# A change to a kernel

A Trainium2 kernel in raw Bass. Each change is traced through the code before it is run; then its result is given, and at the end why.

## The inputs

The reference program's inputs, by name, type and shape:

~~~text
x: float32 [12500, 16]
src: int32 [412500]
dst: int32 [412500]
edge_attr_8: float32 [412500, 8]
edge_weight1: float32 [412500, 1]
L0_gnn_edge_w: float32 [3, 8, 256]
L0_gnn_edge_b: float32 [3, 256]
L0_gnn_root_w: float32 [3, 16, 16]
L0_gnn_root_b: float32 [3, 16]
L0_gnn_bn_gamma: float32 [2, 16]
L0_gnn_bn_beta: float32 [2, 16]
L0_gnn_pred_w: float32 [16, 16]
L0_gnn_pred_b: float32 [16]
L1_gnn_W: float32 [16, 16]
L1_gnn_b: float32 [16]
~~~

## The kernel

This version passes the check below. Parts that the changes do not touch are left out, as marked.

~~~python
import numpy as np
# ... lines 2 to 8 stand in the diff
P = 128
N, D, EF, E, LAYERS = 12500, 16, 8, 412500, 3
FB = EF + 1
ROW = FB * D
NB = -(-N // P)
NPAD = NB * P
LAST = N - (NB - 1) * P
T = 26
CHUNKS = 124
STREAM = T * CHUNKS
EPAD = P * STREAM
SLOTS = 2
GB = 7
# ... lines 22 to 31 stand in the diff
def build(nc, io):
    ctx = ExitStack()
    def sb(name, shape, dt=F32):
        return ctx.enter_context(nc.sbuf_tensor(name, shape, dt))
    def sem(name):
        return Count(ctx.enter_context(nc.semaphore(name)))
    def slots(make, name, *a):
        return [make(f"{name}{s}", *a) for s in range(SLOTS)]
    with ctx:
# ... lines 41 to 46 stand in the diff
        dst = sb("dst", [P, STREAM], I32)
        same = sb("same", [P, STREAM])
        x = sb("x_res", [P, NB, D])
        h = sb("h", [P, NB, D])
        agg = sb("agg", [P, NB, D])
        root = sb("root", [P, NB, D])
        tmp = sb("tmp", [P, NB, D])
        ident = sb("ident", [P, P])
# ... lines 55 to 60 stand in the diff
        gamma = sb("gamma", [P, LAYERS - 1, D])
        beta = sb("beta", [P, LAYERS - 1, D])
        ends_i = sb("ends_i", [P, NB], I32)
        has = sb("has", [P, NB])
        cnt = sb("cnt", [P, NB])
        cum = sb("cum", [P, NB])
        tot = sb("tot", [P, NB])
# ... lines 68 to 73 stand in the diff
        head_lo = sb("head_lo", [P, P])
        head_hi = sb("head_hi", [P, NB])
        head_lo_i = sb("head_lo_i", [P, 2], I32)
        row_i = sb("row_i", [D, 3, P], I32)
# ... lines 78 to 81 left out
        carry = sb("carry", [P, D + 1])
        carry_hi = sb("carry_hi", [P, NB, D])
        idx = slots(sb, "idx", [P, T], I32)
        G = slots(sb, "gathered", [P, T, ROW])
# ... lines 86 to 101 stand in the diff
        s_free = slots(sem, "s_free")
        s_idx = slots(sem, "s_idx")
        s_run = slots(sem, "s_run")
        s_runfree = slots(sem, "s_runfree")
        s_step = sem("s_step")
        s_hot = slots(sem, "s_hot")
        s_hotfree = slots(sem, "s_hotfree")
        s_hs = slots(sem, "s_hs")
        s_tr = slots(sem, "s_tr")
        s_hT = slots(sem, "s_hT")
# ... lines 112 to 117 stand in the diff
        s_tab = sem("s_tab")
        s_out = sem("s_out")
        tick = {e: sem(f"s_tick_{e}") for e in ("pool", "act", "dve", "pe", "sp")}
        programs = {e: [] for e in ("sync", "gpsimd", "scalar", "vector", "tensor")}
        def on(engine):
            return programs[engine].append
        def gate(eng, who, s, value):
            eng.wait_ge(s.sem, value)
            eng.sem_inc(tick[who].sem, 1)
        def bump(s, n=1):
            s.n += n
            return s.n
# ... lines 130 to 136 stand in the diff
                e.dma_start(tile[tuple(slice(None) for _ in shape)], ap).then_inc(s_in.sem, 16)
        on("sync")(sync_start)
        bump(s_in, 16 * len(loads))
        IN_ALL = s_in.n
        def step(e, ins):
            ins.then_inc(s_step.sem, 1)
            s_step.n += 1
            e.wait_ge(s_step.sem, s_step.n)
        def tt(e, out, a, b, op):
            return e.tensor_tensor(out, a, b, op)
        INIT_ALL = 3 + 2 * SLOTS
        def vector_start(e):
            e.memset(ones[:, :], 1.0).then_inc(s_init.sem, 1)
            e.memset(zeros[:, :], 0.0).then_inc(s_init.sem, 1)
            for s in range(SLOTS):
                e.memset(hs[s][:, :], 1.0).then_inc(s_init.sem, 1)
                e.memset(run[s][:, :, :], 0.0).then_inc(s_init.sem, 1)
                e.memset(G[s][:, 0, 0:1], 0.0).then_inc(s_free[s].sem, 1)
            e.memset(carry[:, D:D + 1], 1.0).then_inc(s_init.sem, 1)
            e.wait_ge(s_in.sem, IN_ALL)
            e.wait_ge(s_init.sem, INIT_ALL)
# ... lines 158 to 170 left out
            step(e, e.tensor_scalar(head_hi[:, :], lanes[:, 0:NB], edge_m[:, 1:2], None, ALU.is_equal))
            rf, rpl, rpf = (row_i[:, k, :] for k in range(3))
            tt(e, row_m[:, 0, :], rf, rpl, ALU.is_equal)
            step(e, tt(e, row_m[:, 1, :], rpf, rpl, ALU.is_equal))
# ... lines 175 to 181 stand in the diff
                    e.sem_inc(c.sem, 1)
            on(engine)(f)
            for c in counts:
                c.n = 1
# ... lines 186 to 192 stand in the diff
        def spread(t):
            return t.unsqueeze(2).to_broadcast([P, NB, D])
        def norm_relu():
# ... lines 196 to 199 left out
            def vec(e):
                step(e, e.tensor_reduce(stat[:, :], x[:, :, :], AX.X, ALU.add))
                step(e, e.tensor_scalar(stat[:, :], stat[:, :], 1.0 / D, None, ALU.mult))
                step(e, tt(e, h[:, :, :], x[:, :, :], spread(stat[:, :]), ALU.subtract))
                step(e, tt(e, tmp[:, :, :], h[:, :, :], h[:, :, :], ALU.mult))
                step(e, e.tensor_reduce(stat2[:, :], tmp[:, :, :], AX.X, ALU.add))
                e.tensor_scalar(stat2[:, :], stat2[:, :], 1.0 / D, LN_EPS, ALU.mult,
                                ALU.add).then_inc(s_v.sem, 1)
                e.wait_ge(s_a.sem, a0 + 1)
                step(e, e.reciprocal(stat2[:, :], stat[:, :]))
                step(e, tt(e, tmp[:, :, :], h[:, :, :], spread(stat2[:, :]), ALU.mult))
                step(e, e.tensor_scalar(h[:, :, :], tmp[:, :, :], 0.0, None, ALU.max))
            on("vector")(vec)
            def act(e):
                e.wait_ge(s_v.sem, v0)
                e.activation(stat[:, :], stat2[:, :], ACT.Sqrt).then_inc(s_a.sem, 1)
            on("scalar")(act)
# ... lines 217 to 223 stand in the diff
                 dict(hs=s_hs, tr=s_tr, hT=s_hT, mm=s_mm, rows=s_rows, rf=s_rowsfree).items()}
            per_bank = 512 // width if width * GB > 512 else GB
            pieces = [(k, min(per_bank, GB - k)) for k in range(0, GB, per_bank)]
            store_sems = slots(sem, f"s_store{len(programs['sync'])}_") if store else None
            def act(e):
                e.wait_ge(s_v.sem, v_ready)
                with e.Fori(0, GROUPS // SLOTS) as i:
                    for s in range(SLOTS):
                        gate(e, "act", s_tr[s], i + b["tr"][s])
                        hf = h[:, :, :].rearrange("p b d -> p (b d)")
                        e.copy(hs[s][:, 0:GB * D],
                               hf[:, bass.ds((i * SLOTS + s) * GB * D, GB * D)]).then_inc(s_hs[s].sem, 1)
                    for s in range(SLOTS):
                        gate(e, "act", s_tr[s], i + b["tr"][s] + 1)
                        gate(e, "act", s_mm[s], i + b["mm"][s])
                        e.copy(hT[s][:, :], pT[s][0:GB * D + 1, 0:P]).then_inc(s_hT[s].sem, 1)
            on("scalar")(act)
            def pe(e):
                if wait_weights is not None:
                    e.wait_ge(wait_weights[0].sem, wait_weights[1])
                with e.Fori(0, GROUPS // SLOTS) as i:
                    for s in range(SLOTS):
                        gate(e, "pe", s_hs[s], i + b["hs"][s] + 1)
                        e.transpose(pT[s][0:GB * D + 1, 0:P], hs[s][:, :], ident[:, :]).then_inc(s_tr[s].sem, 1)
                    for s in range(SLOTS):
                        gate(e, "pe", s_hT[s], i + b["hT"][s] + 1)
                        gate(e, "pe", s_rows[s], i + b["rows"][s])
                        for n, (k, m) in enumerate(pieces):
                            ins = e.matmul(pY[s][:, n, 0:m * width], hT[s][:, :],
                                           weights[:, k * width:(k + m) * width], start=True, stop=True)
                        ins.then_inc(s_mm[s].sem, 1)
            on("tensor")(pe)
            def vec(e):
                with e.Fori(0, GROUPS // SLOTS) as i:
                    for s in range(SLOTS):
                        gate(e, "dve", s_mm[s], i + b["mm"][s] + 1)
                        if store:
                            gate(e, "dve", s_rowsfree[s], i + b["rf"][s])
                        for n, (k, m) in enumerate(pieces):
                            ps = pY[s][:, n, 0:m * width].rearrange("p (b c) -> p b c", c=width)
                            ins = out_fn(e, s, ps, i * SLOTS + s, k, m)
                        ins.then_inc(s_rows[s].sem, 1)
            on("vector")(vec)
            it = GROUPS // SLOTS
            if store:
                def sp(e):
                    with e.Fori(0, it) as i:
# ... lines 271 to 274 left out
                        for s in range(SLOTS):
                            gate(e, "sp", store_sems[s], i * 16 + 16)
                            e.sem_inc(s_rowsfree[s].sem, 1)
                    e.sem_inc(s_tab.sem, 1)
                on("sync")(sp)
                bump(s_tab)
# ... lines 281 to 287 stand in the diff
                for c, v in ready.get("act", ()):
                    e.wait_ge(c.sem, v)
# ... lines 290 to 297 stand in the diff
                    e.wait_ge(c.sem, v)
                with e.Fori(0, iters) as i:
                    for s in range(SLOTS):
                        gate(e, "pool", s_idx[s], i + b_idx[s] + 1)
                        for t in range(steps):
                            e.indirect_dma_start(
                                out=G[s][:, t, 0:width], out_offset=None, in_=table[:, :],
# ... lines 305 to 409 stand in the diff
            return v
        def node_ends():
            p0, v0 = s_p.n, s_v.n
            hf = [c.n for c in s_hotfree]
            bump(s_p)
            bump(s_v, 2)
            def vec1(e):
                for s in range(SLOTS):
                    e.wait_ge(s_hotfree[s].sem, hf[s])
                e.tensor_copy(cnt[:, :], pC[:, 0:NB]).then_inc(s_v.sem, 1)
                e.wait_ge(s_p.sem, p0 + 1)
# ... lines 421 to 426 left out
                e.tensor_copy(ends_i[:, :], cum[:, :]).then_inc(s_v.sem, 1)
            on("vector")(vec1)
            def pe(e):
                e.wait_ge(s_v.sem, v0 + 1)
                e.matmul(pC[:, NB:2 * NB], ones[:, :], cnt[:, :], start=True, stop=True)
                e.matmul(pC[:, 2 * NB:3 * NB], upper[:, :], cnt[:, :], start=True, stop=True
                         ).then_inc(s_p.sem, 1)
            on("tensor")(pe)
            return v0 + 2
        def nodes(name, is_max, ends_ready):
# ... lines 437 to 442 left out
            def vec_carry(e):
                e.wait_ge(s_run[(CHUNKS - 1) % SLOTS].sem, run_v)
                e.tensor_copy(state[:, :], run_last[:, T - 1, :]).then_inc(s_v.sem, 1)
                e.wait_ge(s_p.sem, p0 + 1)
# ... lines 447 to 456 left out
                e.memset(sink[:, :], 0.0).then_inc(s_v.sem, 1)
                e.wait_ge(s_p.sem, p0 + 2)
                step(e, e.tensor_copy(carry[:, 0:D], pT[1][:, 0:D]))
                e.tensor_tensor(carry_hi[:, :, :], head_hi[:, :].unsqueeze(2).to_broadcast([P, NB, D]),
                                carry[:, 0:D].unsqueeze(1).to_broadcast([P, NB, D]),
                                ALU.mult).then_inc(s_v.sem, 1)
            on("vector")(vec_carry)
            rows_b = [c.n for c in s_rows]
            def pe(e):
                e.wait_ge(s_v.sem, v0 + 1)
                e.transpose(pT[0][0:D, 0:P], state[:, :], ident[:, :]).then_inc(s_p.sem, 1)
                e.wait_ge(s_v.sem, v0 + 2)
                e.transpose(pT[1][:, 0:D], carry_row[:, :], ident[0:D, 0:D]).then_inc(s_p.sem, 1)
                e.wait_ge(s_v.sem, v0 + 3)
                for s in range(SLOTS):
                    e.wait_ge(s_rows[s].sem, rows_b[s])
                flat = carry_hi[:, :, :].rearrange("p b d -> p (b d)")
                w = NB * D // 4
                for k in range(4):
                    e.matmul(pY[k // 2][:, k % 2, 0:w], head_lo[:, :], flat[:, k * w:(k + 1) * w],
                             start=True, stop=True)
# ... lines 478 to 492 stand in the diff
                w = NB * D // 4
                if is_max:
                    step(e, e.tensor_scalar(stat[:, :], pY[0][:, 2, 0:NB], BIG, -BIG, ALU.mult, ALU.add))
                    for k in range(4):
                        ins = e.tensor_copy(tflat[:, k * w:(k + 1) * w], pY[k // 2][:, k % 2, 0:w])
# ... lines 498 to 500 left out
                else:
                    for k in range(4):
                        ins = tt(e, tflat[:, k * w:(k + 1) * w], flat[:, k * w:(k + 1) * w],
# ... lines 504 to 507 left out
        def batch_norm(layer):
# ... lines 509 to 517 left out
            def vec(e):
                step(e, tt(e, agg[:, :, :], agg[:, :, :], root[:, :, :], ALU.add))
                pads_to_zero(e, agg)
                e.tensor_reduce(bn[:, 0, :], agg[:, :, :].rearrange(per_feature), AX.X, ALU.add
                                ).then_inc(s_v.sem, 1)
                e.wait_ge(s_p.sem, p0 + 1)
# ... lines 524 to 527 left out
                e.tensor_reduce(bn[:, 0, :], tmp[:, :, :].rearrange(per_feature), AX.X, ALU.add
                                ).then_inc(s_v.sem, 1)
                e.wait_ge(s_p.sem, p0 + 2)
                e.tensor_scalar(bn[:, 1, :], pT[0][:, 0:D], 1.0 / N, BN_EPS, ALU.mult, ALU.add
                                ).then_inc(s_v.sem, 1)
# ... lines 533 to 539 left out
            def pe(e):
                for k in range(2):
                    e.wait_ge(s_v.sem, v0 + 1 + k)
                    e.matmul(pT[0][:, 0:D], ones[:, :], bn[:, 0, :], start=True, stop=True
                             ).then_inc(s_p.sem, 1)
            on("tensor")(pe)
            def act(e):
                e.wait_ge(s_v.sem, v0 + 3)
                e.activation(bn[:, 2, :], bn[:, 1, :], ACT.Sqrt).then_inc(s_a.sem, 1)
            on("scalar")(act)
            publish_h()
        norm_relu()
# ... lines 552 to 562 stand in the diff
            def conv_out(e, s, ps, g, k, m):
                e.tensor_copy(rows[s][:, k:k + m, :], ps[:, :, 0:ROW])
# ... lines 565 to 574 stand in the diff
            if layer < LAYERS - 1:
                batch_norm(layer)
            else:
# ... lines 578 to 587 left out
        all_rows = [c.n for c in s_rows]
        def order_x(e):
            for s in range(SLOTS):
                e.wait_ge(s_rows[s].sem, all_rows[s])
# ... lines 592 to 597 stand in the diff
            e.dma_start(max_table.rearrange("(b p) c -> p b c", p=P), h[:, :, :]).then_inc(max_stored.sem, 16)
        on("sync")(store_h)
# ... lines 600 to 606 stand in the diff
        on("vector")(take_agg)
        publish_h()
        node_product(lin_w[:, 1, :], D, residual_out, False)
        done = [c.n for c in s_rows]
        def write_out(e):
            for s in range(SLOTS):
                e.wait_ge(s_rows[s].sem, done[s])
            e.dma_start(io["out"], x[:, :, :]).then_inc(s_out.sem, 16)
# ... lines 615 to 627 left out
def kernel(**inputs):
    import concourse.bacc as _bacc
    from concourse.bass_utils import run_bass_kernel_spmd as _run
    def streams(a, fill):
        a = np.asarray(a).reshape(E, -1)
        out = np.full((EPAD, a.shape[1]), fill, a.dtype)
        out[:E] = a
        return out.reshape(P, -1)
# ... lines 636 to 642 left out
    dst = streams(f["dst"], NPAD - 1)
# ... lines 644 to 649 left out
    conv_w = []
    for layer in range(LAYERS):
# ... lines 652 to 658 left out
    order = np.arange(P)
    arrays = {
        "src": streams(f["src"], 0), "dst": dst, "attr": streams(f["edge_attr_8"], 0),
        "weight": streams(f["edge_weight1"], 0),
# ... lines 663 to 668 stand in the diff
        "gamma": np.broadcast_to(f["L0_gnn_bn_gamma"], (P, LAYERS - 1, D)),
        "beta": np.broadcast_to(f["L0_gnn_bn_beta"], (P, LAYERS - 1, D)),
        "borders": np.stack([first, last, prev_last, next_first], axis=1),
# ... lines 672 to 675 left out
    io = {k[3:]: nc.dram_tensor(k, v.shape, mybir.dt.from_np(v.dtype), kind="ExternalInput").ap()
          for k, v in arrays.items()}
    io["out"] = nc.dram_tensor("out", (P, NB, D), F32, kind="ExternalOutput").ap()
    build(nc, io)
    got = _run(nc, [arrays], core_ids=[0]).results[0]["out"]
    return np.asarray(got).transpose(1, 0, 2).reshape(NPAD, D)[:N]
~~~

## The check

Each version is built for the chip and then run in the instruction-level simulator with its race detector on. The run must end, and the outputs must be finite and agree with the reference within bounds. A version can fail by a data race, a semaphore race, a deadlock, NaN or inf, wrong values, a read of memory that it has not written, or a refusal by the build. The simulator fills memory that was never written with NaN and refuses most reads of bytes that still belong to an earlier tile. The race detector takes semaphore waits and drains, with what follows from them, as order. Queue order serves between TensorE's matmuls and transposes, except in the row-tile case below; on another engine it does not order a compute instruction's write after an earlier compute instruction's read, whatever the distance. It also counts as data races, when nothing orders them, two engines on one PSUM bank and 32-partition quadrant, reads included; two matmuls from different row tiles of one tiling mode into one bank and quadrant; and two Pool instructions in which different Q7 cores both read or both write the same 16 partitions, the cores being counted from each operand's start partition. A wait on an engine's compute instruction covers its earlier compute instructions. Most reads of SBUF or PSUM bytes last written under another tensor's name are refused, padding included.

## Change 1, to the kernel above

~~~diff
--- before.py
+++ after.py
@@ -2,7 +2,7 @@
 import concourse.bass as bass
 from concourse import mybir
 from contextlib import ExitStack
-F32, BF16, I32 = mybir.dt.float32, mybir.dt.bfloat16, mybir.dt.int32
+F32, BF16, F16, I32 = mybir.dt.float32, mybir.dt.bfloat16, mybir.dt.float16, mybir.dt.int32
 ALU = mybir.AluOpType
 ACT = mybir.ActivationFunctionType
 AX = mybir.AxisListType
@@ -22,10 +22,16 @@
 GROUPS = NB // GB
 CW = ROW + D
 PER_BANK = 512 // CW
+TP = 7
+TG = T - TP
+QUARTERS = 4
+FARS = -(-NB // QUARTERS)
+PE_EDGES = TP * P
+FAR = 2.0 ** 126
 BIG = 1.5e38
 LN_EPS = BN_EPS = 1e-5
 assert EPAD >= E and E > (P - 1) * STREAM and GROUPS * GB == NB and GROUPS % SLOTS == 0
-assert CHUNKS % SLOTS == 0
+assert CHUNKS % SLOTS == 0 and CHUNKS <= P and TP == GB and FARS * D <= 512
 class Count:
     def __init__(self, sem):
         self.sem, self.n = sem, 0
@@ -41,6 +47,8 @@
         conv_table = nc.dram_tensor("conv_table", (NPAD, ROW), F32, kind="Internal").ap()
         max_table = nc.dram_tensor("max_table", (NPAD, D), F32, kind="Internal").ap()
         scanned = nc.dram_tensor("scanned", (EPAD, D), F32, kind="Internal").ap()
+        key_rows = nc.dram_tensor("key_rows", (CHUNKS, PE_EDGES), F16, kind="Internal").ap()
+        far_rows = nc.dram_tensor("far_rows", (CHUNKS, PE_EDGES), F16, kind="Internal").ap()
         conv_rows = conv_table.rearrange("(b p) c -> p b c", p=P)
         scanned_rows = scanned.rearrange("(p t) c -> p (t c)", p=P)
         src = sb("src", [P, STREAM], I32)
@@ -55,6 +63,7 @@
         upper = sb("upper", [P, P])
         ones = sb("ones", [P, P])
         lanes = sb("lanes", [P, P])
+        lanes_b = sb("lanes_b", [P, P], BF16)
         real = sb("real", [P, 1])
         conv_w = sb("conv_w", [GB * D + 1, GB * CW])
         lin_w = sb("lin_w", [GB * D + 1, 2, GB * D])
@@ -68,6 +77,7 @@
         stat = sb("stat", [P, NB])
         stat2 = sb("stat2", [P, NB])
         bn = sb("bn", [P, 4, D])
+        sink = sb("sink", [P, 1])
         zeros = sb("zeros", [P, P], BF16)
         edge_i = sb("edge_i", [P, 4], I32)
         edge_m = sb("edge_m", [P, 6])
@@ -86,16 +96,29 @@
         attr = slots(sb, "attr", [P, T, EF])
         msg = sb("msg", [P, T, D])
         run = slots(sb, "run", [P, T, D])
-        dst_lo = slots(sb, "dst_lo", [P, T], I32)
-        dst_hi = slots(sb, "dst_hi", [P, T], I32)
+        dst_i = slots(sb, "dst_i", [P, 2, T], I32)
+        dst_b = slots(sb, "dst_b", [P, 2, T], BF16)
         hot_lo = slots(sb, "hot_lo", [P, T, P], BF16)
         hot_hi = slots(sb, "hot_hi", [P, T, NB], BF16)
+        parts = [sb(f"part{k}", [P, FARS * QUARTERS, D], BF16) for k in range(3)]
+        quarter_lane = sb("quarter_lane", [P, QUARTERS])
+        far_mask = sb("far_mask", [FARS, FARS, D], BF16)
+        keys = slots(sb, "keys", [P, PE_EDGES], F16)
+        fars = slots(sb, "fars", [FARS, PE_EDGES], F16)
+        hot_key = slots(sb, "hot_key", [P, QUARTERS, PE_EDGES], BF16)
+        not_far = slots(sb, "not_far", [FARS, PE_EDGES], BF16)
+        xe = slots(sb, "xe", [P, TP * D])
+        xeT = sb("xeT", [TP * D, P])
+        pe_src = sb("pe_src", [CHUNKS, PE_EDGES], I32)
+        pe_tmp = sb("pe_tmp", [CHUNKS, PE_EDGES], I32)
         hs = slots(sb, "hs", [P, GB * D + 1])
         hT = slots(sb, "hT", [GB * D + 1, P])
         rows = slots(sb, "rows", [P, GB, ROW])
         pT = [ctx.enter_context(nc.psum_tensor(f"pT{s}", [P, 512], F32)) for s in range(SLOTS)]
         pY = [ctx.enter_context(nc.psum_tensor(f"pY{s}", [P, 3, 512], F32)) for s in range(SLOTS)]
         pC = pT[1]
+        pE = pY[0]
+        pG = [pY[1][:, k, 0:FARS * D] for k in range(2)]
         s_in = sem("s_in")
         s_w = sem("s_w")
         s_init = sem("s_init")
@@ -112,6 +135,14 @@
         s_mm = slots(sem, "s_mm")
         s_rows = slots(sem, "s_rows")
         s_rowsfree = slots(sem, "s_rowsfree")
+        s_keys = sem("s_keys")
+        s_hotk = slots(sem, "s_hotk")
+        s_gath = sem("s_gath")
+        s_pick = sem("s_pick")
+        s_xt = sem("s_xt")
+        s_xeT = sem("s_xeT")
+        s_prod = sem("s_prod")
+        s_rowsG = slots(sem, "s_rowsG")
         s_v = sem("s_v")
         s_p = sem("s_p")
         s_a = sem("s_a")
@@ -130,7 +161,8 @@
         loads = [(src, io["src"]), (dst, io["dst"]), (x, io["x"]), (ident, io["ident"]),
                  (upper, io["upper"]), (lanes, io["lanes"]), (real, io["real"]),
                  (lin_w, io["lin_w"]), (gamma, io["gamma"]), (beta, io["beta"]),
-                 (edge_i, io["borders"]), (row_i, io["borders_row"]), (conv_w, io["conv_w"][0])]
+                 (edge_i, io["borders"]), (pe_src, io["pe_src"]),
+                 (quarter_lane, io["quarter_lane"]), (far_mask, io["far_mask"]), (row_i, io["borders_row"]), (conv_w, io["conv_w"][0])]
         def sync_start(e):
             for tile, ap in loads:
                 shape = list(tile.shape)
@@ -175,7 +207,22 @@
             step(e, tt(e, row_m[:, 2, :], row_m[:, 0, :], row_m[:, 1, :], ALU.mult))
             e.tensor_scalar(row_m[:, 3, :], row_m[:, 0, :], BIG, -BIG, ALU.mult, ALU.add)
             step(e, e.tensor_scalar(row_m[:, 4, :], row_m[:, 2, :], BIG, -BIG, ALU.mult, ALU.add))
+            e.tensor_copy(lanes_b[:, :], lanes[:, :])
+            for part in parts:
+                e.memset(part[:, NB:FARS * QUARTERS, :], 0.0)
+            step(e, e.tensor_scalar(pe_tmp[:, :], pe_src[:, :], QUARTERS * P - 1, None, ALU.bitwise_and))
+            step(e, e.tensor_copy(keys[0][0:CHUNKS, :], pe_tmp[:, :]))
+            step(e, e.tensor_scalar(pe_tmp[:, :], pe_src[:, :], 9, None, ALU.logical_shift_right))
+            e.tensor_copy(keys[1][0:CHUNKS, :], pe_tmp[:, :]).then_inc(s_v.sem, 1)
         on("vector")(vector_start)
+        bump(s_v)
+        def sync_keys(e):
+            e.wait_ge(s_v.sem, 1)
+            for ap, half in ((key_rows, keys[0]), (far_rows, keys[1])):
+                e.dma_start(ap, half[0:CHUNKS, :]).then_inc(s_keys.sem, 16)
+            e.wait_ge(s_keys.sem, 32)
+        on("sync")(sync_keys)
+        assert QUARTERS * P == 1 << 9
         def credits(name, engine, counts):
             def f(e):
                 for c in counts:
@@ -186,7 +233,10 @@
         for c in s_free:
             c.n = 1
         credits("sp", "sync", s_runfree + s_rowsfree)
-        credits("pe", "tensor", s_tr + s_mm + s_hotfree)
+        credits("pe", "tensor", s_tr + s_mm + s_hotfree + [s_prod])
+        credits("act", "scalar", s_rowsG)
+        credits("dve", "vector", [s_pick, s_pick])
+        s_pick.n = 2
         credits("dve", "vector", s_rows)
         for c in s_rows:
             c.n = 1
@@ -217,7 +267,7 @@
             publish_h()
         def publish_h():
             bump(s_v)
-            on("vector")(lambda e: e.tensor_copy(tmp[:, 0, 0:1], h[:, 0, 0:1]).then_inc(s_v.sem, 1))
+            on("vector")(lambda e: e.memset(sink[:, :], 0.0).then_inc(s_v.sem, 1))
         def node_product(weights, width, out_fn, store, wait_weights=None):
             v_ready = s_v.n
             b = {k: [c.n for c in cs] for k, cs in
@@ -281,7 +331,7 @@
             for cs in (s_hs, s_tr, s_hT, s_mm, s_rows) + ((s_rowsfree,) if store else ()):
                 for c in cs:
                     bump(c, it)
-        def gather(name, indices, ready, table, width, steps, iters, vec_chunk, extra_ready=None):
+        def gather(name, indices, ready, table, width, steps, stride, iters, vec_chunk=None, act_after=None):
             got = slots(sem, f"s_got_{name}")
             b_free, b_idx = [c.n for c in s_free], [c.n for c in s_idx]
             def act(e):
@@ -290,8 +340,10 @@
                 with e.Fori(0, iters) as i:
                     for s in range(SLOTS):
                         gate(e, "act", s_free[s], i + b_free[s])
-                        e.copy(idx[s][:, 0:steps], indices[:, bass.ds((i * SLOTS + s) * steps, steps)]
+                        e.copy(idx[s][:, 0:steps], indices[:, bass.ds((i * SLOTS + s) * stride, steps)]
                                ).then_inc(s_idx[s].sem, 1)
+                        if act_after is not None:
+                            act_after(e, i, s)
             on("scalar")(act)
             def pool(e):
                 for c, v in ready.get("pool", ()):
@@ -305,105 +357,274 @@
                                 in_offset=bass.IndirectOffsetOnAxis(ap=idx[s][:, t:t + 1], axis=0)
                             ).then_inc(got[s].sem, 16)
             on("gpsimd")(pool)
-            def vec(e):
-                base = s_step.n
-                per = [0]
-                def chain(ins):
-                    ins.then_inc(s_step.sem, 1)
-                    per[0] += 1
-                    return per[0]
-                with e.Fori(0, iters) as i:
-                    PER = vec_chunk.steps * SLOTS
-                    def order(ins):
-                        k = chain(ins)
-                        gate(e, "dve", s_step, base + i * PER + k)
-                    for s in range(SLOTS):
-                        gate(e, "dve", got[s], (i + 1) * (16 * steps))
-                        vec_chunk(e, i, s, order)
-                    assert per[0] == PER, (per[0], PER)
-                s_step.n += PER * iters
-            on("vector")(vec)
+            if vec_chunk is not None:
+                def vec(e):
+                    with e.Fori(0, iters) as i:
+                        for s in range(SLOTS):
+                            gate(e, "dve", got[s], (i + 1) * (16 * steps))
+                            vec_chunk(e, i, s)
+                on("vector")(vec)
             for c in s_free + s_idx:
                 bump(c, iters)
-        def edges(name, table, width, attr_dram, attr_width, ready, is_max, count):
+            return got
+        def edges(name, table, width, attr_dram, attr_width, ready, is_max, count, v_parts):
             iters = CHUNKS // SLOTS
-            b_free, b_run, b_rf = ([c.n for c in cs] for cs in (s_free, s_run, s_runfree))
-            b_hot, b_hf = ([c.n for c in cs] for cs in (s_hot, s_hotfree))
+            b_free, b_run, b_rf, b_hot, b_hf, b_hotk, b_rg = (
+                [c.n for c in cs] for cs in (s_free, s_run, s_runfree, s_hot, s_hotfree, s_hotk, s_rowsG))
+            b_gath, b_pick, b_xt, b_xeT, b_prod = (c.n for c in (s_gath, s_pick, s_xt, s_xeT, s_prod))
             loaded = slots(sem, f"s_attr_{name}")
+            keyed = slots(sem, f"s_keyed_{name}")
             stored = slots(sem, f"s_stored_{name}")
+            HEAD = 3
+            def load_keys(e, n, s):
+                e.dma_start(keys[s][:, :], key_rows[bass.ds(n, 1), :].to_broadcast([P, PE_EDGES])
+                            ).then_inc(keyed[s].sem, 16)
+                e.dma_start(fars[s][:, :], far_rows[bass.ds(n, 1), :].to_broadcast([FARS, PE_EDGES])
+                            ).then_inc(keyed[s].sem, 16)
+            def sp_pair(e, i, more_keys):
+                for s in range(SLOTS):
+                    gate(e, "sp", s_free[s], i + b_free[s])
+                    e.dma_start(attr[s][:, :, 0:attr_width].rearrange("p t f -> p (t f)")
+                                if attr_width == EF else attr1[s],
+                                attr_dram[:, bass.ds((i * SLOTS + s) * T * attr_width, T * attr_width)]
+                                ).then_inc(loaded[s].sem, 16)
+                    if more_keys:
+                        gate(e, "sp", s_hotk[s], i + b_hotk[s] + 1)
+                        load_keys(e, i * SLOTS + s + SLOTS, s)
+                for s in range(SLOTS):
+                    gate(e, "sp", s_run[s], i + b_run[s] + 1)
+                    e.dma_start(scanned_rows[:, bass.ds((i * SLOTS + s) * T * D, T * D)],
+                                run[s][:, :, :].rearrange("p t d -> p (t d)")).then_inc(stored[s].sem, 16)
+                for s in range(SLOTS):
+                    gate(e, "sp", stored[s], i * 16 + 16)
+                    e.sem_inc(s_runfree[s].sem, 1)
             def sp(e):
-                with e.Fori(0, iters) as i:
-                    for s in range(SLOTS):
-                        gate(e, "sp", s_free[s], i + b_free[s])
-                        e.dma_start(attr[s][:, :, 0:attr_width].rearrange("p t f -> p (t f)")
-                                    if attr_width == EF else attr1[s],
-                                    attr_dram[:, bass.ds((i * SLOTS + s) * T * attr_width, T * attr_width)]
-                                    ).then_inc(loaded[s].sem, 16)
-                    for s in range(SLOTS):
-                        gate(e, "sp", s_run[s], i + b_run[s] + 1)
-                        e.dma_start(scanned_rows[:, bass.ds((i * SLOTS + s) * T * D, T * D)],
-                                    run[s][:, :, :].rearrange("p t d -> p (t d)")).then_inc(stored[s].sem, 16)
-                    for s in range(SLOTS):
-                        gate(e, "sp", stored[s], i * 16 + 16)
-                        e.sem_inc(s_runfree[s].sem, 1)
+                for s in range(SLOTS):
+                    if b_hotk[s]:
+                        e.wait_ge(s_hotk[s].sem, b_hotk[s])
+                    load_keys(e, s, s)
+                with e.Fori(0, iters - 1) as i:
+                    sp_pair(e, i, True)
+                sp_pair(e, iters - 1, False)
                 e.sem_inc(s_tab.sem, 1)
             on("sync")(sp)
             bump(s_tab)
-            def chunk(e, i, s, order):
-                c = i * SLOTS + s
+            def after(i, s):
+                return (i, 1) if s == 0 else (i + 1, 0)
+            def pe_step(e, i, s, j):
+                g = s * TP + j
+                bank = g % 2
+                gate(e, "pe", s_pick, i * (SLOTS * TP) + (b_pick + g - 1))
+                for q in range(QUARTERS):
+                    for k, part in enumerate(parts):
+                        view = part[:, :, :].rearrange("p (r q) d -> p q r d", q=QUARTERS)[:, q]
+                        e.matmul(pG[bank], hot_key[s][:, q, j * P:(j + 1) * P], view,
+                                 start=(q == 0 and k == 0), stop=False)
+                e.matmul(pG[bank], not_far[s][:, j * P:(j + 1) * P], far_mask[:, :, :],
+                         start=False, stop=True).then_inc(s_gath.sem, 1)
+            def pe_body(e, i, s, more, counted):
+                o = 1 - s
+                ni, ns = after(i, s)
+                n = i * SLOTS + s
+                for j in range(HEAD, TP):
+                    pe_step(e, i, s, j)
+                if more:
+                    gate(e, "pe", s_hotk[ns], ni + (b_hotk[ns] + 1))
+                    pe_step(e, ni, ns, 0)
+                if not is_max:
+                    gate(e, "pe", s_pick, n * TP + (TP + b_pick))
+                    e.transpose(pT[0][0:TP * D, 0:P], xe[s][:, :], ident[:, :]).then_inc(s_xt.sem, 1)
+                if more:
+                    pe_step(e, ni, ns, 1)
+                if not is_max:
+                    gate(e, "pe", s_xeT, n + (1 + b_xeT))
+                    gate(e, "pe", s_rowsG[o], i + (b_rg[o] + s))
+                    wv = conv_w[0:TP * D, :].rearrange("p (b c) -> p b c", c=CW)
+                    for k, m in PE_PIECES:
+                        ins = e.matmul(pE[:, k // PER_BANK, 0:m * ROW], xeT[:, :], wv[:, k:k + m, 0:ROW],
+                                       start=True, stop=True)
+                    ins.then_inc(s_prod.sem, 1)
+                if counted:
+                    pe_count(e, i - 1, s)
+                if more:
+                    pe_step(e, ni, ns, 2)
+            def pe_count(e, i, s):
+                gate(e, "pe", s_hot[s], i + (b_hot[s] + 1))
+                for t in range(T):
+                    ins = e.matmul(pC[:, 0:NB], hot_lo[s][:, t, :], hot_hi[s][:, t, :],
+                                   start=False, stop=False, skip_group_check=True)
+                ins.then_inc(s_hotfree[s].sem, 1)
+            rows_taken = [c.n for c in s_rows]
+            def pe(e):
+                e.wait_ge(s_v.sem, v_parts)
+                for s in range(SLOTS):
+                    e.wait_ge(s_rows[s].sem, rows_taken[s])
+                if count:
+                    e.wait_ge(s_init.sem, INIT_ALL)
+                    e.matmul(pC[:, 0:NB], zeros[:, :], zeros[:, 0:NB], start=True, stop=False,
+                             skip_group_check=True).then_inc(s_p.sem, 1)
+                e.wait_ge(s_hotk[0].sem, b_hotk[0] + 1)
+                for j in range(HEAD):
+                    pe_step(e, 0, 0, j)
+                for s in range(SLOTS):
+                    pe_body(e, 0, s, True, False)
+                with e.Fori(1, iters - 1) as i:
+                    for s in range(SLOTS):
+                        pe_body(e, i, s, True, count)
+                for s in range(SLOTS):
+                    pe_body(e, iters - 1, s, s == 0, count)
+                if count:
+                    for s in range(SLOTS):
+                        pe_count(e, iters - 1, s)
+            on("tensor")(pe)
+            if count:
+                bump(s_p)
+                for cc in s_hot + s_hotfree:
+                    bump(cc, iters)
+            def act_rows(e, i, s):
+                n = i * SLOTS + s
+                if is_max:
+                    gate(e, "act", s_pick, n * TP + (TP + b_pick))
+                    e.copy(G[s][:, TG:T, 0:D], xe[s][:, :].rearrange("p (t d) -> p t d", d=D)
+                           ).then_inc(s_rowsG[s].sem, 1)
+                    return
+                gate(e, "act", s_xt, n + (1 + b_xt))
+                gate(e, "act", s_prod, n + b_prod)
+                e.copy(xeT[:, :], pT[0][0:TP * D, 0:P]).then_inc(s_xeT.sem, 1)
+                gate(e, "act", s_prod, n + (1 + b_prod))
+                for k, m in PE_PIECES:
+                    ins = e.copy(G[s][:, TG + k:TG + k + m, :],
+                                 pE[:, k // PER_BANK, 0:m * ROW].rearrange("p (t c) -> p t c", c=ROW))
+                ins.then_inc(s_rowsG[s].sem, 1)
+            def hots(e, i, s):
+                gate(e, "dve", keyed[s], i * 32 + 32)
+                for q in range(QUARTERS):
+                    e.tensor_scalar(hot_key[s][:, q, :], keys[s][:, :], quarter_lane[:, q:q + 1], None,
+                                    ALU.is_equal)
+                e.tensor_scalar(not_far[s][:, :], fars[s][:, :], quarter_lane[0:FARS, 0:1], -FAR,
+                                ALU.not_equal, ALU.mult).then_inc(s_hotk[s].sem, 1)
+            def pick(e, i, s, j):
+                g = s * TP + j
+                gate(e, "dve", s_gath, i * (SLOTS * TP) + (b_gath + g + 1))
+                e.tensor_reduce(xe[s][:, j * D:(j + 1) * D], pG[g % 2].rearrange("p (r d) -> p d r", d=D),
+                                AX.X, ALU.max).then_inc(s_pick.sem, 1)
+            MARKS = (1 if is_max else 3) + (2 if count else 0)
+            base = [0]
+            def body(e, i, s, hot, pick_next, pick_head, got):
+                n = i * SLOTS + s
+                ni, ns = after(i, s)
+                marks = [0]
+                def mark(ins):
+                    ins.then_inc(s_step.sem, 1)
+                    marks[0] += 1
+                    return marks[0]
+                def need(k):
+                    gate(e, "dve", s_step, n * MARKS + (base[0] + k))
+                def pick_rest(j):
+                    if pick_next:
+                        pick(e, ni, ns, j)
+                def pick_first(j):
+                    if pick_head:
+                        pick(e, i + 1, s, j)
+                if hot:
+                    hots(e, i + 1, s)
+                pick_rest(3)
+                gate(e, "dve", got[s], i * (16 * TG) + 16 * TG)
                 gate(e, "dve", loaded[s], i * 16 + 16)
                 g = G[s]
                 if is_max:
-                    tt(e, msg[:, :, :], g[:, :, 0:D], attr1[s].unsqueeze(2).to_broadcast([P, T, D]),
-                       ALU.mult).then_inc(s_free[s].sem, 1)
-                    order(e.memset(sink[:, :], 0.0))
+                    pick_rest(4)
+                    gate(e, "dve", s_rowsG[s], i + (b_rg[s] + 1))
+                    m_all = mark(tt(e, msg[:, :, :], g[:, :, 0:D],
+                                    attr1[s].unsqueeze(2).to_broadcast([P, T, D]), ALU.mult))
+                    pick_rest(5)
+                    need(m_all)
+                    e.sem_inc(s_free[s].sem, 1)
+                    pick_rest(6)
                 else:
-                    g4 = g[:, :, 0:EF * D].rearrange("p t (f d) -> p t f d", d=D)
-                    order(tt(e, g4, g4, attr[s][:, :, :].unsqueeze(3).to_broadcast([P, T, EF, D]), ALU.mult))
-                    e.tensor_reduce(msg[:, :, :], g[:, :, :].rearrange("p t (f d) -> p t d f", d=D),
-                                    AX.X, ALU.add).then_inc(s_free[s].sem, 1)
-                    order(e.memset(sink[:, :], 0.0))
+                    def product(a, b):
+                        g4 = g[:, a:b, 0:EF * D].rearrange("p t (f d) -> p t f d", d=D)
+                        return mark(tt(e, g4, g4, attr[s][:, a:b, :].unsqueeze(3).to_broadcast(
+                            [P, b - a, EF, D]), ALU.mult))
+                    def total(a, b):
+                        return e.tensor_reduce(msg[:, a:b, :], g[:, a:b, :].rearrange(
+                            "p t (f d) -> p t d f", d=D), AX.X, ALU.add)
+                    half = T // 2
+                    m_a = product(0, half)
+                    pick_rest(4)
+                    gate(e, "dve", s_rowsG[s], i + (b_rg[s] + 1))
+                    m_b = product(half, T)
+                    pick_rest(5)
+                    need(m_a)
+                    total(0, half)
+                    pick_rest(6)
+                    need(m_b)
+                    m_all = mark(total(half, T))
+                    pick_first(0)
+                    need(m_all)
+                    e.sem_inc(s_free[s].sem, 1)
                 gate(e, "dve", s_runfree[s], i + b_rf[s])
-                flags = same[:, bass.ds(c * T, T)]
+                flags = same[:, bass.ds(n * T, T)]
                 for d in range(D):
                     ins = e.tensor_tensor_scan(run[s][:, :, d], flags, msg[:, :, d],
                                                run[1 - s][:, T - 1, d:d + 1],
                                                ALU.add if is_max else ALU.mult,
                                                ALU.max if is_max else ALU.add)
-                ins.then_inc(s_run[s].sem, 1)
-                order(e.memset(sink[:, :], 0.0))
+                    if d == D - 1:
+                        ins.then_inc(s_run[s].sem, 1)
+                    if d == D // 2 and not is_max:
+                        pick_first(1)
+                if is_max:
+                    pick_first(0)
+                    pick_first(1)
+                pick_first(2)
                 if count:
                     gate(e, "dve", s_hotfree[s], i + b_hf[s])
-                    dchunk = dst[:, bass.ds(c * T, T)]
-                    e.tensor_scalar(dst_lo[s][:, :], dchunk, P - 1, None, ALU.bitwise_and)
-                    order(e.tensor_scalar(dst_hi[s][:, :], dchunk, 7, None, ALU.logical_shift_right))
-                    tt(e, hot_lo[s][:, :, :], dst_lo[s][:, :].unsqueeze(2).to_broadcast([P, T, P]),
-                       lanes[:, :].unsqueeze(1).to_broadcast([P, T, P]), ALU.is_equal)
-                    tt(e, hot_hi[s][:, :, :], dst_hi[s][:, :].unsqueeze(2).to_broadcast([P, T, NB]),
-                       lanes[:, 0:NB].unsqueeze(1).to_broadcast([P, T, NB]), ALU.is_equal
-                       ).then_inc(s_hot[s].sem, 1)
-            chunk.steps = (2 if is_max else 3) + (1 if count else 0)
-            if count:
-                def pe(e):
-                    e.wait_ge(s_init.sem, INIT_ALL)
-                    e.matmul(pC[:, 0:NB], zeros[:, :], zeros[:, 0:NB], start=True, stop=False,
-                             skip_group_check=True).then_inc(s_p.sem, 1)
-                    with e.Fori(0, iters) as i:
-                        for s in range(SLOTS):
-                            gate(e, "pe", s_hot[s], i + b_hot[s] + 1)
-                            for t in range(T):
-                                ins = e.matmul(pC[:, 0:NB], hot_lo[s][:, t, :], hot_hi[s][:, t, :],
-                                               start=False, stop=False, skip_group_check=True)
-                            ins.then_inc(s_hotfree[s].sem, 1)
-                on("tensor")(pe)
-                bump(s_p)
-                for cc in s_hot + s_hotfree:
-                    bump(cc, iters)
-            gather(name, src, ready, table, width, T, iters, chunk)
-            for cc in s_run + s_runfree:
+                    dchunk = dst[:, bass.ds(n * T, T)]
+                    e.tensor_scalar(dst_i[s][:, 0, :], dchunk, P - 1, None, ALU.bitwise_and)
+                    need(mark(e.tensor_scalar(dst_i[s][:, 1, :], dchunk, 7, None, ALU.logical_shift_right)))
+                    need(mark(e.tensor_copy(dst_b[s][:, :, :], dst_i[s][:, :, :])))
+                    for k, hot_t, w in ((0, hot_lo[s], P), (1, hot_hi[s], NB)):
+                        ins = tt(e, hot_t[:, :, :], dst_b[s][:, k, :].unsqueeze(2).to_broadcast([P, T, w]),
+                                 lanes_b[:, 0:w].unsqueeze(1).to_broadcast([P, T, w]), ALU.is_equal)
+                    ins.then_inc(s_hot[s].sem, 1)
+                gate(e, "dve", s_run[s], i + (b_run[s] + 1))
+                assert marks[0] == MARKS
+            got = gather(name, src, ready, table, width, TG, T, iters, None, act_rows)
+            def vec(e):
+                base[0] = s_step.n
+                for s in range(SLOTS):
+                    hots(e, 0, s)
+                for j in range(TP):
+                    pick(e, 0, 0, j)
+                for j in range(HEAD):
+                    pick(e, 0, 1, j)
+                with e.Fori(0, iters - 1) as i:
+                    for s in range(SLOTS):
+                        body(e, i, s, True, True, True, got)
+                body(e, iters - 1, 0, False, True, False, got)
+                body(e, iters - 1, 1, False, False, False, got)
+                s_step.n += MARKS * CHUNKS
+            on("vector")(vec)
+            for cc in s_run + s_runfree + s_hotk + s_rowsG:
                 bump(cc, iters)
+            for cc in (s_gath, s_pick):
+                bump(cc, CHUNKS * TP)
+            if not is_max:
+                for cc in (s_xt, s_xeT, s_prod):
+                    bump(cc, CHUNKS)
+        PE_PIECES = [(k, min(PER_BANK, TP - k)) for k in range(0, TP, PER_BANK)]
+        def parts_of_h():
+            v = bump(s_v)
+            def vec(e):
+                step(e, e.tensor_copy(parts[0][:, 0:NB, :], h[:, :, :]))
+                step(e, tt(e, tmp[:, :, :], h[:, :, :], parts[0][:, 0:NB, :], ALU.subtract))
+                step(e, e.tensor_copy(parts[1][:, 0:NB, :], tmp[:, :, :]))
+                step(e, tt(e, tmp[:, :, :], tmp[:, :, :], parts[1][:, 0:NB, :], ALU.subtract))
+                e.tensor_copy(parts[2][:, 0:NB, :], tmp[:, :, :]).then_inc(s_v.sem, 1)
+            on("vector")(vec)
+            return v
         attr1 = [a[:, :, :].rearrange("p t f -> p (t f)")[:, 0:T] for a in attr]
-        sink = sb("sink", [P, 1])
         def hand_over_vec():
             v = bump(s_v)
             on("vector")(lambda e: e.memset(sink[:, :], 0.0).then_inc(s_v.sem, 1))
@@ -478,15 +699,16 @@
                 e.matmul(pY[0][:, 2, 0:NB], head_lo[:, :], head_hi[:, :], start=True, stop=True
                          ).then_inc(s_p.sem, 1)
             on("tensor")(pe)
-            def chunk(e, i, s, order):
+            def chunk(e, i, s):
                 flat = agg[:, :, :].rearrange("p b d -> p (b d)")
                 e.tensor_copy(flat[:, bass.ds((i * SLOTS + s) * GB * D, GB * D)].rearrange("p (b d) -> p b d", d=D),
                               G[s][:, 0:GB, 0:D]).then_inc(s_free[s].sem, 1)
-                order(e.memset(sink[:, :], 0.0))
-            chunk.steps = 1
             gather(name, ends_i, {"act": [(s_v, ends_ready)], "pool": [(s_tab, tab)]},
-                   scanned, D, GB, GROUPS // SLOTS, chunk)
+                   scanned, D, GB, GB, GROUPS // SLOTS, chunk)
+            taken = [c.n for c in s_free]
             def vec_fix(e):
+                for s in range(SLOTS):
+                    e.wait_ge(s_free[s].sem, taken[s])
                 e.wait_ge(s_p.sem, p0 + 3)
                 flat = agg[:, :, :].rearrange("p b d -> p (b d)")
                 tflat = tmp[:, :, :].rearrange("p b d -> p (b d)")
@@ -552,11 +774,10 @@
         ends_ready = None
         for layer in range(LAYERS):
             if layer:
-                mm = [c.n for c in s_mm]
+                prod = s_prod.n
                 nxt = layer
-                def load_w(e, mm=mm, nxt=nxt):
-                    for s in range(SLOTS):
-                        e.wait_ge(s_mm[s].sem, mm[s])
+                def load_w(e, prod=prod, nxt=nxt):
+                    e.wait_ge(s_prod.sem, prod)
                     e.dma_start(conv_w[:, :], io["conv_w"][nxt]).then_inc(s_w.sem, 16)
                 on("sync")(load_w)
                 bump(s_w, 16)
@@ -565,10 +786,11 @@
                 flat = root[:, :, :].rearrange("p b d -> p (b d)")
                 return e.tensor_copy(flat[:, bass.ds(g * (GB * D) + k * D, m * D)].rearrange(
                     "p (b d) -> p b d", d=D), ps[:, :, ROW:CW])
+            v_parts = parts_of_h()
             node_product(conv_w, CW, conv_out, True,
                          (s_w, s_w.n) if layer else (s_in, IN_ALL))
             edges(f"conv{layer}", conv_table, ROW, io["attr"], EF, {"pool": [(s_tab, s_tab.n)],
-                  "act": [(s_in, IN_ALL)]}, False, layer == 0)
+                  "act": [(s_in, IN_ALL)]}, False, layer == 0, v_parts)
             if layer == 0:
                 ends_ready = node_ends()
             nodes(f"end{layer}", False, ends_ready)
@@ -592,6 +814,7 @@
         on("vector")(order_x)
         norm_relu()
         h_ready = s_v.n
+        v_parts = parts_of_h()
         max_stored = sem("s_max_table")
         def store_h(e):
             e.wait_ge(s_v.sem, h_ready)
@@ -600,7 +823,7 @@
         def to_max(e):
             step(e, e.tensor_scalar(same[:, :], same[:, :], BIG, -BIG, ALU.mult, ALU.add))
         on("vector")(to_max)
-        edges("max", max_table, D, io["weight"], 1, {"pool": [(max_stored, 16)]}, True, False)
+        edges("max", max_table, D, io["weight"], 1, {"pool": [(max_stored, 16)]}, True, False, v_parts)
         nodes("end_max", True, ends_ready)
         def take_agg(e):
             step(e, e.tensor_copy(h[:, :, :], agg[:, :, :]))
@@ -663,6 +886,10 @@
         "x": x.reshape(NB, P, D).transpose(1, 0, 2),
         "ident": np.eye(P, dtype=np.float32),
         "upper": (order[:, None] <= order[None, :]).astype(np.float32),
+        "quarter_lane": (order[:, None] + P * np.arange(QUARTERS)).astype(np.float32),
+        "far_mask": np.eye(FARS, dtype=np.float32).astype(mybir.dt.np(BF16))[:, :, None].repeat(D, 2),
+        "pe_src": streams(f["src"], 0).reshape(P, CHUNKS, T)[:, :, TG:].transpose(1, 2, 0).reshape(
+            CHUNKS, PE_EDGES),
         "lanes": np.broadcast_to(order.astype(np.float32), (P, P)),
         "real": (order < LAST).astype(np.float32)[:, None],
         "lin_w": lin_w, "conv_w": np.stack(conv_w),
~~~

### Trace

1. The diff in order.
- Constants: TP=7, TG=19, QUARTERS=4, FARS=25, PE_EDGES=896.
- DRAM `key_rows`, `far_rows`; SBUF `lanes_b`, `sink` (moved), `dst_i`, `dst_b`, `parts`, `quarter_lane`, `far_mask`, `keys`, `fars`, `hot_key`, `not_far`, `xe`, `xeT`, `pe_src`, `pe_tmp`.
- PSUM views: pE = pY[0], pG = banks 0 and 1 of pY[1].
- New semaphores and credits: `s_pick` 2, `s_prod` 1, `s_rowsG` 1 each.
- Start code builds the keys; `sync_keys` stores them. `publish_h` writes `sink`.
- `gather` gets a stride, an optional vector part and `act_after`.
- `edges` is rewritten; `parts_of_h` is new. `vec_fix` waits `s_free`; `load_w` waits `s_prod`. Host arrays are added.

2. Space per partition. src, dst, same 38688; five node tiles 31360; four squares 2048; conv_w and lin_w 5376; G 29952; attr, msg, run 6656; hot_lo/hi 23504. That makes 137584. New: parts 9600, far_mask 800, keys and fars 7168, hot_key 14336, not_far 3584, xe and xeT 1408, pe_src and pe_tmp 7168: 181648. hs, hT, rows 9992; carry_hi 6272; row_i 1536; head_lo 512; vectors, stats, dst_i/b, lanes_b and other small tiles about 5060: about 205020. The hidden declarations hold, among others, row_m (at least 5·512 = 2560) and carry_row (about 512): at least about 208100, against about 208 KiB. The margin is below 5 KiB, and the exact hidden bytes are not printed; the printed ones fit. PSUM stays at 2+6 = 8 banks.

3. Does the key arithmetic select the right node? Node n = b·128+p, so n & 511 = (b%4)·128+p and n>>9 = b//4. The view "p (r q) d" has b = 4r+q, and `quarter_lane` is p+128q. Integers to 511 are exact in fp16. The host order (chunk, t, p) matches `j*P:(j+1)*P`. Pad blocks 98 and 99 of each part are memset. For r ≠ far the mask adds −2^126; for r = far it adds zero. The max over r therefore returns the three bf16 parts summed, which carry about 24 bits. 25·16 = 400 fp32 fits a bank. Values close.

4. Are bytes written before reading? `pe_tmp` and `keys[0]` are separated by `step`. `keys[1]` increments s_v to 1; sync waits 1, stores both, waits s_keys 32, and only then can `load_keys` overwrite the halves. `lanes_b` and the pad memsets precede stepped instructions. `quarter_lane`, `far_mask` and `pe_src` are inside IN_ALL. hots waits keyed ≥ 32(i+1), the full count of two DMAs, and the next pair for that slot is issued only after s_hotk. Closed by those full counts.

5. The pG ring. `pe_step` waits `i*14 + 2 + g - 1`. Step 0 needs 1, step 1 needs 2, both met by credits; step 2 needs 3, so pick 0 is complete. For i=30, g=0: 421 = 2 credits + 419 picks, so picks 0..418 are complete and bank 0 (last used by step 418) is free. Step 419 may still be read in bank 1, a different bank. The last step, 867 at i=61, g=13, waits 854+14=868: picks 0..865. Closed.

6. Can hot_key be overwritten while PE reads it? `hots(e, i+1, s)` stands at the start of body n; picks 3..6 of chunk n ran in body n−1, and each waits s_gath, which rides on the last matmul of the group. Chunk (0,0) has all seven picks in the prelude. Closed. xe[s] is rewritten by `pick_first` after `gate(... s_rowsG[s] ...)`, which follows prod n, the xeT copy and the transpose; in max it follows Act's own read of xe.

7. pE and xeT. Act waits `n + b_prod`: n=0 gives the credit 1; n=50 gives 51, so product 49 is complete. PE waits `s_rowsG[o] ≥ i + b_rg + s`: for (0,0) slot 1 credit 1; for (0,1) slot 0 value 2, the copy of chunk 0; for (61,1) 63, chunk (61,0). The three pieces use 432, 432 and 144 columns in banks 0..2. pT[0] is retransposed after PE has waited s_xeT. Counts lie in pT[1], away from all of them. Before the first use, `rows_taken` covers the node-product readers.

8. Does the pipeline stall? Vector body n wants picks 3..6 of n+1 and, for conv, row product n. PE body n gives product n, then body n+1 gives those steps. `pick_first(2)` wants step 2 of n+2, behind product n+1 and the count of slot trip i−1. Product n+1 needs picks of n+1 (already made) and Act's copies. Act's idx gate for n+1 was released in body n−1. The count needs s_hot from the earlier trip. hots for n+2 ran at the top of body n. SP reaches that load after pair i−1 is stored, which earlier bodies allow. At the end (61,0) has no head, and (61,1) has neither head nor next. No cycle.

9. Vector order after the memset waits left. Product halves are marks 1 and 2, total is mark 3, counting adds two: MARKS 5; max has 1. `need(m_a)` precedes total(0,13), `need(m_b)` total(13,26). s_free rises after `need(m_all)`. Scans read msg after m_all; the body ends with the s_run wait, so next msg and run accesses are ordered. dst_i is covered by the waited copy, and dst_b rewrites by s_hotfree. Count matmuls number 62 per slot: trips 1..61 do i−1, then the tail does 61. Closed.

10. parts_of_h: each tmp dependency is stepped, and the final copy carries s_v=v; PE waits v_parts. Old part reads ended under s_gath. Act in node_product waits at least v. In max, `to_max` steps after it.

11. Other moves. load_w at layer 1 waits 125 products, later than the node matmuls on the same PE. vec_fix waits 1+62·(edges)+7·(nodes) releases of each slot, so agg is complete. Node stride is GB. G[s][:,19:26] is written by Act and 0:19 by Pool, both after s_free, and each is waited before the product that reads it. Unused row 112 of conv_w would carry a bias; whether its ROW columns are zero lies in left-out lines.

12. Does the K=25 mask matmul race with the K=128 group? Both start at partition 0, so both are at row position 0, and they accumulate in one group. The Trainium skill says that matmuls complete in program order and that a collision concerns different row tiles of one tiling mode; those two are not such a pair.

13. Weighed: no fault follows from the printed lines. The riskiest new access is hot_key/pG reuse, closed by the s_gath and s_pick waits. Residual doubt sits on the SBUF margin, the K=25 matmul and the hidden bias row. The forecast is a pass.

Verdict before the run: it passes the check (chance of passing: 77 in 100).

### Result

The version passed the check.

## Why change 1 passed

A near version failed with a data race:

~~~text
RaceCondition: Single-core race (core 0)
READ(agg) without proper synchronization with prior op WRITE(agg) which is DVE instruction #4749, but this READ is only synchronized with DVE instructions through #4748.
Prior Instruction I-2546 : DVE TensorCopy out=[dt.float32@agg_set:R[DVE_tmp_2555][[1568, 128], [1, 112]]] in=[dt.float32@gathered0_set:[[3744, 128], [144, 7], [1, 16]]]  update:S[s_free0]++1
Current Instruction I-2576 : DVE TensorTensor out=[dt.float32@tmp_set+1176:[[1568, 128], [1, 392]]] in=[dt.float32@agg_set+1176:[[1568, 128], [1, 392]], dt.float32@pY1_set+512:[[1536, 128], [1, 392]]] op=AluOpType.add  update:S[s_step]++1
~~~

From that version to this one:

~~~diff
--- before.py
+++ after.py
@@ -706,5 +706,8 @@
             gather(name, ends_i, {"act": [(s_v, ends_ready)], "pool": [(s_tab, tab)]},
                    scanned, D, GB, GB, GROUPS // SLOTS, chunk)
+            taken = [c.n for c in s_free]
             def vec_fix(e):
+                for s in range(SLOTS):
+                    e.wait_ge(s_free[s].sem, taken[s])
                 e.wait_ge(s_p.sem, p0 + 3)
                 flat = agg[:, :, :].rearrange("p b d -> p (b d)")
~~~

The easiest place to break was the node gather. Its old chunk ended with `order(e.memset(sink[:, :], 0.0))`, whose `s_step` wait followed each copy into `agg`. The change removes that, leaving only `.then_inc(s_free[s].sem, 1)`. `vec_fix` on the same engine then reads `agg`.

`taken` is read after `gather` bumps `s_free`. In layer 0 it is 1+62+7 = 70 per slot, reached only by the last copy, so `e.wait_ge(s_free[s].sem, taken[s])` covers both slots.

The near version lacks only those lines. Its message names a copy from `gathered0_set` and a read of `agg_set+1176`, 392 wide (k=3), synchronised only through #4748. Likely #4749 is trip 6, slot 0, writing elements 1344 to 1455. Earlier trips are covered because each gather waited for the slot's previous release; nothing waited for the last pair.

The deciding rule is the message's: a Vector read needs a synchronised earlier Vector write, whatever the queue order. The Trainium skill's Vector engine page also says that the drain between operations does not make a same-engine read after a write safe. It adds that one intervening operation removed the staleness it measured; the near version on a chip is not run.

The trace in hindsight. The forecast was right. Step 11 decided it: "vec_fix waits 1+62·(edges)+7·(nodes) releases of each slot, so agg is complete" recounts to 70 in layer 0. It did not say that the wait replaces the removed memset gate.

One phrase in step 11 is false: "load_w at layer 1 waits 125 products". The value is 125, but one is the credit, so 124 products; the order still holds.

Step 9 is loose where it says "Count matmuls number 62 per slot": 62 is the number of count groups per slot, and each group issues T = 26 matmuls.

The other recounts agree: about 205020 bytes, gates 421 and 868, `s_rowsG` 63, 5 marks with counting. Step 2's last bytes and step 11's bias row rested on left-out lines. The pass settles that the build fits and that the values are in bounds. It also settles step 12 for the checker only.

To carry over. When a Vector loop loses a per-trip wait and keeps only a slot-release increment, check that a wait (here, for the final release of every slot) or an explicit drain orders the next Vector reader after the loop's last writes, since the ring itself covers only the earlier trips.
